# A change to a kernel

A Trainium2 kernel in Tile for eight cores. Each change is traced through the code before it is run; then its result is given, and at the end why.

## The inputs

From the reference program:

~~~python
kernel_name = 'mk_hybrid_d1_jaxref_r8_f5436a'
~~~

The reference program's inputs, by name, type and shape, before any split over the cores:

~~~text
L0_attn_a_x: bfloat16 [1, 2048, 256]
L0_attn_a_w_q: bfloat16 [256, 256]
L0_attn_a_w_k: bfloat16 [256, 256]
L0_attn_a_w_v: bfloat16 [256, 256]
L0_attn_a_w_o: bfloat16 [256, 256]
L0_attn_b_weight_qkv: bfloat16 [768, 256]
L0_attn_b_weight_out: bfloat16 [256, 256]
L0_ffn_SU_ug: bfloat16 [256]
L0_ffn_SU_dp: bfloat16 [1024]
L0_ffn_Wscale_ug: bfloat16 [2048]
L0_ffn_Wscale_dp: bfloat16 [256]
L0_ffn_W_up: bfloat16 [1024, 256]
L0_ffn_W_gate: bfloat16 [1024, 256]
L0_ffn_W_down: bfloat16 [256, 1024]
~~~

## The kernel

This version passes the check below. Lines that stand in the diff are not repeated here, as marked.

~~~python
# ... lines 1 to 16 stand in the diff
        "L0_ffn_W_gate": (ALL, None),
        "L0_ffn_W_down": (ALL, None),
        "L0_ffn_Wscale_dp": (ALL,),
        "L0_attn_b_weight_out": (ALL, None),
    }
def _hadamard(n):
    h = np.array([[1.0]])
    while h.shape[0] < n:
        h = np.block([[h, h], [h, -h]])
    return h
def kernel(tc, ins, outs):
# ... lines 28 to 47 stand in the diff
        pps = st.enter_context(tc.psum_pool(name="pps", bufs=2))
        ppa = st.enter_context(tc.psum_pool(name="ppa", bufs=1))
# ... lines 50 to 77 stand in the diff
        wvb = cp.tile([128, 2, 256], bf, name="wvb")
        wsc = cp.tile([128, 2], bf, name="wsc")
# ... lines 80 to 295 stand in the diff
                nv = nxt[:].rearrange("p (a t k) f -> p a t (k f)", t=2, k=hh)
# ... lines 297 to 334 stand in the diff
~~~

## The check

Each version is built for the chip and then run in the instruction-level simulator with its race detector on. The run must end, and the outputs must be finite and agree with the reference within bounds. A version can fail by a data race, a semaphore race, a deadlock, NaN or inf, wrong values, a read of memory that it has not written, or a refusal by the build. The simulator fills memory that was never written with NaN and refuses most reads of bytes that still belong to an earlier tile. Tile gives a tile its slot at its first write; tiles of one tag take their slots in the order in which the code first writes them, while other ready work may be reordered; a deadlock over slots is found when the kernel is built. The race detector takes semaphore waits and drains, with what follows from them, as order. Queue order serves between TensorE's matmuls and transposes, except in the row-tile case below; on another engine it does not order a compute instruction's write after an earlier compute instruction's read, whatever the distance. It also counts as data races, when nothing orders them, two engines on one PSUM bank and 32-partition quadrant, reads included; two matmuls from different row tiles of one tiling mode into one bank and quadrant; and two Pool instructions in which different Q7 cores both read or both write the same 16 partitions, the cores being counted from each operand's start partition. A wait on an engine's compute instruction covers its earlier compute instructions. Most reads of SBUF or PSUM bytes last written under another tensor's name are refused, padding included.

## Change 1, to the kernel above

~~~diff
--- before.py
+++ after.py
@@ -1,16 +1,18 @@
 import numpy as np
 import ml_dtypes
+from contextlib import ExitStack
 import concourse.bass as bass
 import concourse.tile as tile
 from concourse import mybir
 bf = mybir.dt.bfloat16
 f32 = mybir.dt.float32
-i32 = mybir.dt.int32
 ACT = mybir.ActivationFunctionType
 OP = mybir.AluOpType
+ET = mybir.EngineType
 ALL = ("core_a", "core_b", "hbm")
 GROUPS = [list(range(8))]
 EPS = 1e-5
+KW = 544
 def input_shard_spec():
     return {
         "L0_ffn_W_up": (ALL, None),
@@ -28,20 +30,24 @@
     nc = tc.nc
     out = outs[0]
     x = ins["L0_attn_a_x"]
-    H = _hadamard(128)
-    consts = np.zeros((128, 128 * 3 + 4 + 32), np.float32)
-    consts[:, 0:128] = np.eye(128)
-    consts[:, 128:256] = H
-    consts[:, 256:384] = -H
-    for m in range(4):
-        consts[:, 384 + m] = ((np.arange(128) // 16) % 4 == m) * 0.25
-    consts[:, 388:420] = 1.0
-    ctab = nc.inline_tensor(consts.astype(ml_dtypes.bfloat16), name="ctab")
-    p_ = np.arange(128)[:, None]
-    masks = np.stack([(8 * np.arange(16)[None, :] + c - p_ >= 0) for c in range(8)])
-    mtab = nc.inline_tensor(masks.astype(np.float32).astype(ml_dtypes.bfloat16), name="mtab")
+    b16 = ml_dtypes.bfloat16
+    ctab_np = np.zeros((128, 384 + 64), np.float32)
+    ctab_np[:, 0:128] = np.eye(128)
+    ctab_np[:, 128:256] = _hadamard(128)
+    ctab_np[:, 256:384] = -_hadamard(128)
+    for r in range(2):
+        for i in range(16):
+            ctab_np[64 * r + i, 384 + np.arange(4) * 16 + i] = 1.0
+    ctab = nc.inline_tensor(ctab_np.astype(b16), name="ctab")
+    m4_np = np.stack([((np.arange(128) // 16) % 4 == m) * 0.25 for m in range(4)], 1).astype(np.float32)
+    m4tab = nc.inline_tensor(m4_np, name="m4tab")
+    mt_np = np.zeros((8, 128, 128), np.float32)
+    for c in range(8):
+        for r in range(2):
+            for i in range(16):
+                mt_np[c, 64 * r + i, :] = np.where(8 * i + c - np.arange(128) >= 0, 0.0, -30000.0)
+    mtab = nc.inline_tensor(mt_np.astype(b16), name="mtab")
     pid = nc.sync.partition_id()
-    from contextlib import ExitStack
     with ExitStack() as st:
         cp = st.enter_context(tc.sbuf_pool(name="cp", bufs=1))
         wp = st.enter_context(tc.sbuf_pool(name="wp", bufs=3))
@@ -50,28 +56,30 @@
         ppm = st.enter_context(tc.psum_pool(name="ppm", bufs=2))
         def mm_tile(shape, dtype=f32):
             return ppm.tile(shape, dtype, name="mm", tag="mm")
-        ct = cp.tile([128, 420], bf, name="ct")
+        ct = cp.tile([128, 448], bf, name="ct")
+        m4 = cp.tile([128, 4], f32, name="m4")
+        mT = cp.tile([128, 128], bf, name="mT")
         xo = cp.tile([128, 2, 256], bf, name="xo")
-        xs = [cp.tile([128, 2, 256], bf, name="x%d" % i) for i in range(8)]
+        xr = cp.tile([128, 256], bf, name="xr")
+        xs = [cp.tile([128, 1 if g < 2 else 2, 256], bf, name="x%d" % g) for g in range(5)]
         wq = cp.tile([128, 2, 256], bf, name="wq")
         wk = cp.tile([128, 2, 256], bf, name="wk")
         wv = cp.tile([128, 2, 256], bf, name="wv")
-        msk = cp.tile([128, 16], bf, name="msk")
-        nc.sync.dma_start(out=xo[:], in_=x[0].rearrange("(h i e) d -> i h e d", h=2, e=8)[:, :, bass.ds(pid, 1), :].rearrange("i h e d -> i h (e d)"))
-        xv = x[0].rearrange("(g c p) d -> g p c d", c=2, p=128)
-        nc.scalar.dma_start(out=xs[0][:], in_=xv[0])
-        nc.gpsimd.dma_start(out=ct[:], in_=ctab[:, :])
-        nc.scalar.dma_start(out=wq[:], in_=ins["L0_attn_a_w_q"].rearrange("(c p) f -> p c f", p=128))
-        nc.sync.dma_start(out=wk[:], in_=ins["L0_attn_a_w_k"].rearrange("(c p) f -> p c f", p=128))
-        nc.sync.dma_start(out=wv[:], in_=ins["L0_attn_a_w_v"].rearrange("(c p) f -> p c f", p=128))
-        nc.sync.dma_start(out=msk[:], in_=mtab[bass.ds(pid, 1), :, :].rearrange("e p f -> p (e f)"))
-        for g in range(1, 8):
-            nc.sync.dma_start(out=xs[g][:], in_=xv[g])
-        ident = ct[:, 0:128]
-        Hm = ct[:, 128:256]
-        Hn = ct[:, 256:384]
-        msk4 = ct[:, 384:388]
-        ones32 = ct[:, 388:420]
+        wo = cp.tile([128, 2, 256], bf, name="wo")
+        def wview(name):
+            return ins[name].rearrange("(c p) f -> p c f", p=128)
+        nc.scalar.dma_start(out=xs[0][:], in_=x[0, 0:128, :].rearrange("(c p) d -> p c d", p=128))
+        xov = x[0].rearrange("(h i e) d -> i h e d", h=2, e=8)
+        nc.sync.dma_start(out=xo[:], in_=xov[:, :, bass.ds(pid, 1), :].rearrange("i h e d -> i h (e d)"))
+        nc.scalar.dma_start(out=ct[:], in_=ctab[:, :])
+        nc.scalar.dma_start(out=wk[:], in_=wview("L0_attn_a_w_k"))
+        nc.sync.dma_start(out=wq[:], in_=wview("L0_attn_a_w_q"))
+        nc.sync.dma_start(out=wv[:], in_=wview("L0_attn_a_w_v"))
+        nc.sync.dma_start(out=mT[:], in_=mtab[bass.ds(pid, 1), :, :].rearrange("e p f -> p (e f)"))
+        nc.sync.dma_start(out=xs[1][:], in_=x[0, 128:256, :].rearrange("(c p) d -> p c d", p=128))
+        nc.sync.dma_start(out=xr[:], in_=x[0, 1024:2048, :].rearrange("(e p) d -> e p d", p=128)[bass.ds(pid, 1), :, :].rearrange("e p d -> p (e d)"))
+        for g in range(2, 5):
+            nc.sync.dma_start(out=xs[g][:], in_=x[0, 256 * (g - 1):256 * g, :].rearrange("(c p) d -> p c d", p=128))
         wu = cp.tile([128, 2, 256], bf, name="wu")
         wd = cp.tile([32, 1024], bf, name="wd")
         wob = cp.tile([32, 256], bf, name="wob")
@@ -80,216 +88,201 @@
         wsd = cp.tile([32, 1], bf, name="wsd")
         su = cp.tile([128, 2], bf, name="su")
         sdp = cp.tile([128, 8], bf, name="sdp")
-        wop = cp.tile([128, 4, 256], bf, name="wop")
-        nc.gpsimd.memset(wop[:], 0.0)
-        nc.gpsimd.dma_start(out=wu[:, 0, :], in_=ins["L0_ffn_W_up"][:, :])
-        nc.gpsimd.dma_start(out=wu[:, 1, :], in_=ins["L0_ffn_W_gate"][:, :])
-        nc.gpsimd.dma_start(out=wd[:], in_=ins["L0_ffn_W_down"][:, :])
-        nc.gpsimd.dma_start(out=wob[:], in_=ins["L0_attn_b_weight_out"][:, :])
-        nc.gpsimd.dma_start(out=wvb[:], in_=ins["L0_attn_b_weight_qkv"].rearrange("(t c p) e -> t p c e", t=3, p=128)[2])
+        nc.gpsimd.dma_start(out=m4[:], in_=m4tab[:, :])
+        nc.sync.dma_start(out=wu[:, 0, :], in_=ins["L0_ffn_W_up"][:, :])
+        nc.sync.dma_start(out=wu[:, 1, :], in_=ins["L0_ffn_W_gate"][:, :])
+        nc.sync.dma_start(out=wd[:], in_=ins["L0_ffn_W_down"][:, :])
+        nc.sync.dma_start(out=wob[:], in_=ins["L0_attn_b_weight_out"][:, :])
+        nc.sync.dma_start(out=wvb[:], in_=ins["L0_attn_b_weight_qkv"].rearrange("(t c p) e -> t p c e", t=3, p=128)[2])
         with nc.allow_non_contiguous_dma(reason="small scale vectors"):
             nc.sync.dma_start(out=wsc[:], in_=ins["L0_ffn_Wscale_ug"].rearrange("(g c p) -> p g c", g=2, c=8)[:, :, bass.ds(pid, 1)].rearrange("p g c -> p (g c)"))
-            nc.gpsimd.dma_start(out=wsd[:], in_=ins["L0_ffn_Wscale_dp"].rearrange("(p f) -> p f", f=1))
-            nc.gpsimd.dma_start(out=su[:], in_=ins["L0_ffn_SU_ug"].rearrange("(c p) -> p c", p=128))
-            nc.gpsimd.dma_start(out=sdp[:], in_=ins["L0_ffn_SU_dp"].rearrange("(c p) -> p c", p=128))
-        wov = ins["L0_attn_a_w_o"].rearrange("(s m d) o -> m d s o", m=4, d=16)
-        for m in range(4):
-            r0 = 32 * m + 16 * (m % 2)
-            nc.gpsimd.dma_start(out=wop[r0:r0 + 16, :, :], in_=wov[m])
-        def layernorm_scalars(srcs, nm_needed, tag):
-            n = len(srcs)
-            st_ = wp.tile([128, n, 6], f32, name="st_" + tag, tag="st" + tag)
-            mv = wp.tile([128, n, 2], f32, name="mv_" + tag, tag="mv" + tag)
-            v = wp.tile([128, n], f32, name="v_" + tag, tag="v" + tag)
-            t = wp.tile([128, n], f32, name="t_" + tag, tag="t" + tag)
-            y = wp.tile([128, n], f32, name="y_" + tag, tag="y" + tag)
-            nm = wp.tile([128, n], f32, name="nm_" + tag, tag="nm" + tag)
-            for i, s in enumerate(srcs):
-                nc.vector.bn_stats(st_[:, i, :], s)
-                nc.vector.bn_aggr(mv[:, i, :], st_[:, i, :])
-            nc.vector.tensor_scalar(v[:], mv[:, :, 1], EPS, None, op0=OP.add)
-            nc.vector.tensor_scalar(y[:].bitcast(i32), v[:].bitcast(i32), -0.5, float(0x5F3759DF), op0=OP.mult, op1=OP.add)
-            for _ in range(2):
-                if n == 1:
-                    nc.vector.scalar_tensor_tensor(t[:], y[:], v[:], y[:], op0=OP.mult, op1=OP.mult)
-                else:
-                    nc.vector.tensor_tensor(t[:], y[:], y[:], op=OP.mult)
-                    nc.vector.tensor_tensor(t[:], t[:], v[:], op=OP.mult)
-                nc.vector.tensor_scalar(t[:], t[:], -0.5, 1.5, op0=OP.mult, op1=OP.add)
-                nc.vector.tensor_tensor(y[:], y[:], t[:], op=OP.mult)
-            if nm_needed:
-                nc.vector.tensor_scalar(nm[:], mv[:, :, 0], -1.0, None, op0=OP.mult)
-            return mv, y, nm
-        def transpose_to(dst, src):
+            nc.sync.dma_start(out=wsd[:], in_=ins["L0_ffn_Wscale_dp"].rearrange("(p f) -> p f", f=1))
+            nc.sync.dma_start(out=su[:], in_=ins["L0_ffn_SU_ug"].rearrange("(c p) -> p c", p=128))
+            nc.sync.dma_start(out=sdp[:], in_=ins["L0_ffn_SU_dp"].rearrange("(c p) -> p c", p=128))
+        nc.sync.dma_start(out=wo[:], in_=wview("L0_attn_a_w_o"))
+        ident = ct[:, 0:128]
+        Hm = ct[:, 128:256]
+        Hn = ct[:, 256:384]
+        irep = ct[:, 384:448].rearrange("p (m q) -> p m q", m=4)
+        nhalf = cp.tile([128, 4], f32, name="nhalf")
+        warm = cp.tile([128, 512], bf, name="warm")
+        every = cp.tile([128, 8, 832], bf, name="every")
+        kvl = [cp.tile([128, KW], bf, name="kv%d" % j) for j in range(8)]
+        kvs = cp.tile([128, KW], bf, name="kvs")
+        kvr = cp.tile([128, 8 * KW], bf, name="kvr")
+        qm = [cp.tile([128, 2, 4, 128], bf, name="qm%d" % h) for h in range(2)]
+        og = [cp.tile([128, 8, 256], bf, name="og%d" % b) for b in range(2)]
+        def kt(j, r, hg):
+            if j < 8:
+                return kvl[j][64 * r:64 * r + 64, hg * 128:(hg + 1) * 128]
+            o = (j - 8) * KW
+            return kvr[64 * r:64 * r + 64, o + hg * 128:o + (hg + 1) * 128]
+        def vaug(j, h):
+            t, o = (kvl[j], 0) if j < 8 else (kvr, (j - 8) * KW)
+            return t[:, o + 256 + 17 * h:o + 288 + 17 * h]
+        def ln_stats(src, mv):
+            s6 = wp.tile([128, 6], f32, name="s6")
+            nc.vector.bn_stats(s6[:], src)
+            nc.vector.bn_aggr(mv, s6[:])
+        def ln_rstd(mv, rs, n):
+            ve = wp.tile([128, 4], f32, name="ve")
+            nc.gpsimd.tensor_scalar(ve[:, 0:n], mv[:, 0:n, 1], EPS, 1.0, op0=OP.add, op1=OP.mult)
+            nc.gpsimd.tensor_tensor(rs[:, 0:n], ve[:, 0:n], nhalf[:, 0:n], op=OP.pow)
+        def norm_dve(dst, src, mv, rs, i):
+            nc.vector.tensor_scalar(dst, src, mv[:, i, 0:1], rs[:, i:i + 1], op0=OP.subtract, op1=OP.mult)
+        def transposes(src):
             pt = mm_tile([128, 2, 128], bf)
             for c in range(2):
                 nc.tensor.transpose(pt[:, c, :], src[:, c * 128:(c + 1) * 128], ident)
-            nc.vector.tensor_copy(dst, pt[:])
-        mv, y, nm = layernorm_scalars([xo[:, h, :] for h in range(2)], False, "o")
-        xnoT = cp.tile([128, 2, 2, 128], bf, name="xnoT")
-        for h in range(2):
-            xno = wp.tile([128, 256], bf, name="xno")
-            nc.vector.tensor_scalar(xno[:], xo[:, h, :], mv[:, h, 0:1], y[:, h:h + 1], op0=OP.subtract, op1=OP.mult)
-            transpose_to(xnoT[:, :, h, :], xno)
-        qp = mm_tile([128, 2, 256])
-        for hg in range(2):
+            return pt
+        def kv_mm(xnT):
+            pk = mm_tile([128, 512])
+            for hg in range(2):
+                for c in range(2):
+                    nc.tensor.matmul(pk[:, hg * 128:(hg + 1) * 128], lhsT=wk[:, c, hg * 128:(hg + 1) * 128], rhs=xnT[:, c, :], start=(c == 0), stop=(c == 1))
             for c in range(2):
-                nc.tensor.matmul(qp[:, hg, :], lhsT=wq[:, c, hg * 128:(hg + 1) * 128], rhs=xnoT[:, c, :, :], start=(c == 0), stop=(c == 1))
-        qs = cp.tile([128, 2, 256], bf, name="qs")
-        nc.vector.tensor_copy(qs[:], qp[:])
-        msk4f = cp.tile([128, 4], f32, name="msk4f")
-        nc.vector.tensor_copy(msk4f[:], msk4)
-        qm = [cp.tile([128, 2, 4, 128], bf, name="qm%d" % h) for h in range(2)]
-        for h in range(2):
-            for m in range(4):
-                nc.vector.tensor_scalar(qm[h][:, :, m, :], qs[:, :, h * 128:(h + 1) * 128], msk4f[:, m:m + 1], None, op0=OP.mult)
-        kv = [None] * 16
-        def produce_chunks(js):
-            mv, y, nm = layernorm_scalars([xs[j // 2][:, j % 2, :] for j in js], True, "k")
-            for i, j in enumerate(js):
-                xn = wp.tile([128, 256], bf, name="xn")
-                if j < 2:
-                    nc.vector.tensor_scalar(xn[:], xs[j // 2][:, j % 2, :], mv[:, i, 0:1], y[:, i:i + 1], op0=OP.subtract, op1=OP.mult)
-                else:
-                    nc.gpsimd.tensor_scalar(xn[:], xs[j // 2][:, j % 2, :], nm[:, i:i + 1], y[:, i:i + 1], op0=OP.add, op1=OP.mult)
-                xnT = wp.tile([128, 2, 128], bf, name="xnT")
-                transpose_to(xnT[:], xn)
-                pk = mm_tile([128, 512])
-                for hg in range(2):
-                    for c in range(2):
-                        nc.tensor.matmul(pk[:, hg * 128:(hg + 1) * 128], lhsT=wk[:, c, hg * 128:(hg + 1) * 128], rhs=xnT[:, c, :], start=(c == 0), stop=(c == 1))
-                for c in range(2):
-                    nc.tensor.matmul(pk[:, 256:512], lhsT=xnT[:, c, :], rhs=wv[:, c, :], start=(c == 0), stop=(c == 1))
-                kv[j] = cp.tile([128, 512], bf, name="kv%d" % j)
-                nc.vector.tensor_copy(kv[j][:], pk[:])
-        acc = [None, None]
-        accs = [None, None]
+                nc.tensor.matmul(pk[:, 256:512], lhsT=xnT[:, c, :], rhs=wv[:, c, :], start=(c == 0), stop=(c == 1))
+            return pk
+        acc = [ppa.tile([128, 4, 128], f32, name="acc%d" % b, tag="acc%d" % b) for b in range(2)]
         first = [[True] * 4, [True] * 4]
-        firsts = [[True] * 4, [True] * 4]
-        def attn_start(b):
-            acc[b] = ppa.tile([128, 4, 128], f32, name="acc%d" % b, tag="acc")
-            accs[b] = ppa.tile([128, 4, 128], f32, name="accs%d" % b, tag="accs")
-        def attn_chunk(b, j, last):
+        def make_sets(b, j):
+            n = 128 - max(0, 16 * (j - 8 * b))
+            return [(b, j, (0,)), (b, j, (1,))] if n > 64 else [(b, j, (0, 1))]
+        def emit_scores(s):
+            b, j, hgs = s
             jd = j - 8 * b
             q0 = max(0, 16 * jd)
             n = 128 - q0
-            diag = jd >= 0
-            sets = [[0], [1]] if n > 64 else [[0, 1]]
-            for hgs in sets:
-                ps = pps.tile([128, 2, 512], f32, name="ps", tag="ps")
-                w = len(hgs) * 4 * n
-                for hi, hg in enumerate(hgs):
+            ps = pps.tile([128, 2, 512], f32, name="ps", tag="ps")
+            for hi, hg in enumerate(hgs):
+                ov = [ps[:, r, hi * 4 * n:(hi + 1) * 4 * n].rearrange("p (m q) -> p m q", m=4) for r in range(2)]
+                for r in range(2):
+                    nc.tensor.matmul(ov[r], lhsT=kt(j, r, hg), rhs=qm[b][64 * r:64 * r + 64, hg, :, q0:128], start=True, stop=(jd < 0))
+                if jd >= 0:
                     for r in range(2):
-                        nc.tensor.matmul(
-                            ps[:, r, hi * 4 * n:(hi + 1) * 4 * n].rearrange("p (m q) -> p m q", m=4),
-                            lhsT=kv[j][64 * r:64 * r + 64, hg * 128:(hg + 1) * 128],
-                            rhs=qm[b][64 * r:64 * r + 64, hg, :, q0:128],
-                            start=True, stop=True)
-                pt = wp.tile([128, 2, len(hgs), 4, n], bf, name="pt", tag="pt%d" % (len(hgs) * n), bufs=3)
-                nc.scalar.activation(pt[:].rearrange("p r g m q -> p r (g m q)"), ps[:, :, 0:w], ACT.Exp)
-                if diag:
-                    for r in range(2):
-                        dv = pt[:, r, :, :, 0:16].rearrange("p g m q -> p (g m) q")
-                        nc.gpsimd.tensor_tensor(dv, dv, msk[:, None, :].broadcast_to([128, 4 * len(hgs), 16]), op=OP.mult)
-                for hi, hg in enumerate(hgs):
-                    for r in range(2):
-                        for m in range(4):
-                            h = hg * 8 + r * 4 + m
-                            c0 = 256 + 32 * (h // 2)
-                            nc.tensor.matmul(acc[b][32 * m:32 * m + 32, hg * 2 + r, q0:128], lhsT=kv[j][:, c0:c0 + 32], rhs=pt[:, r, hi, m, :],
-                                             start=first[b][m], stop=last, skip_group_check=True, tile_position=(0, 32 * m))
-                            first[b][m] = False
+                        nc.tensor.matmul(ov[r][:, :, 0:16], lhsT=mT[64 * r:64 * r + 64, :], rhs=irep[64 * r:64 * r + 64, :, :], start=False, stop=True)
+            w = len(hgs) * 4 * n
+            pt = wp.tile([128, 2, 512], bf, name="pt", tag="pt", bufs=4)
+            nc.scalar.activation(pt[:, :, 0:w], ps[:, :, 0:w], ACT.Exp)
+            return pt
+        def emit_pv(s, pt, last):
+            b, j, hgs = s
+            q0 = max(0, 16 * (j - 8 * b))
+            n = 128 - q0
+            for hi, hg in enumerate(hgs):
+                for r in range(2):
                     for m in range(4):
-                        nc.tensor.matmul(accs[b][32 * m:32 * m + 32, hg * 2:hg * 2 + 2, q0:128], lhsT=ones32, rhs=pt[:, :, hi, m, :],
-                                         start=firsts[b][m], stop=last, skip_group_check=True, tile_position=(0, 32 * m))
-                        firsts[b][m] = False
-        x1 = [None, None]
-        og = [cp.tile([128, 8, 256], bf, name="og%d" % b) for b in range(2)]
-        def lnT(src):
-            mv, y, nm = layernorm_scalars([src[:]], False, "t")
-            xn = wp.tile([128, 256], bf, name="xnt")
-            nc.vector.tensor_scalar(xn[:], src[:], mv[:, 0, 0:1], y[:, 0:1], op0=OP.subtract, op1=OP.mult)
-            xT = wp.tile([128, 2, 128], bf, name="xTt")
-            transpose_to(xT[:], xn)
-            return xT
-        def ffn(xr, dst):
-            xT = lnT(xr)
-            a = wp.tile([128, 8, 128], bf, name="a_ffn")
-            for u in range(2):
-                pg = mm_tile([128, 4, 128])
-                pu = mm_tile([128, 4, 128])
-                for i in range(4):
-                    for c in range(2):
-                        nc.tensor.matmul(pg[:, i, :], lhsT=every[:, u * 4 + i, 256 + c * 128:256 + (c + 1) * 128], rhs=xT[:, c, :], start=(c == 0), stop=(c == 1))
-                for i in range(4):
-                    for c in range(2):
-                        nc.tensor.matmul(pu[:, i, :], lhsT=every[:, u * 4 + i, c * 128:(c + 1) * 128], rhs=xT[:, c, :], start=(c == 0), stop=(c == 1))
-                th = wp.tile([128, 4, 128], f32, name="th")
-                nc.scalar.activation(th[:], pg[:], ACT.Tanh, scale=0.5)
-                sg = wp.tile([128, 4, 128], f32, name="sg")
-                nc.vector.scalar_tensor_tensor(sg[:], th[:], 1.0, pg[:], op0=OP.add, op1=OP.mult)
-                nc.vector.scalar_tensor_tensor(a[:, u * 4:u * 4 + 4, :], sg[:], 0.5, pu[:], op0=OP.mult, op1=OP.mult)
-            py = mm_tile([128, 256])
-            for i in range(8):
-                nc.tensor.matmul(py[:], lhsT=a[:, i, :], rhs=every[:, :, 512 + i * 32:512 + (i + 1) * 32], start=(i == 0), stop=(i == 7))
-            nc.vector.tensor_tensor(dst[:], py[:], xr[:], op=OP.add)
-        def tail(b):
-            rec = wp.tile([128, 4, 128], f32, name="rec")
-            nc.vector.reciprocal(rec[:], accs[b][:])
-            on = wp.tile([128, 4, 128], bf, name="on")
-            nc.vector.tensor_tensor(on[:], acc[b][:], rec[:], op=OP.mult)
-            py = mm_tile([128, 256])
-            for s in range(4):
-                nc.tensor.matmul(py[:], lhsT=on[:, s, :], rhs=wop[:, s, :], start=(s == 0), stop=(s == 3))
-            xa = wp.tile([128, 256], f32, name="xa")
-            nc.vector.tensor_tensor(xa[:], py[:], xo[:, b, :], op=OP.add)
-            xb = wp.tile([128, 256], f32, name="xb")
-            ffn(xa, xb)
-            xT = lnT(xb)
-            py = mm_tile([128, 256])
-            for c in range(2):
-                nc.tensor.matmul(py[:], lhsT=xT[:, c, :], rhs=every[:, :, 768 + c * 32:768 + (c + 1) * 32], start=(c == 0), stop=(c == 1))
-            xc = wp.tile([128, 256], f32, name="xc")
-            nc.vector.tensor_tensor(xc[:], py[:], xb[:], op=OP.add)
-            xd = wp.tile([128, 256], bf, name="xd")
-            ffn(xc, xd)
-            with tc.collective(replica_groups=GROUPS, shared_outs=[og[b][:]], sems=1) as cc:
+                        h = hg * 8 + r * 4 + m
+                        o = (hi * 4 + m) * n
+                        nc.tensor.matmul(acc[b][32 * m:32 * m + 32, hg * 2 + r, q0:128], lhsT=vaug(j, h), rhs=pt[:, r, o:o + n],
+                                         start=first[b][m], stop=last, skip_group_check=True, tile_position=(0, 32 * m))
+                        first[b][m] = False
+        def produce(j, src, dst, rs_pack=None):
+            if rs_pack is None:
+                mv = wp.tile([128, 1, 2], f32, name="mvk")
+                rs = wp.tile([128, 1], f32, name="rsk")
+                ln_stats(src, mv[:, 0, :])
+                ln_rstd(mv, rs, 1)
+                i = 0
+            else:
+                mv, rs, i = rs_pack
+            xn = wp.tile([128, 256], bf, name="xnk")
+            if j == 0:
+                norm_dve(xn[:], src, mv, rs, i)
+            else:
+                nm = wp.tile([128, 1], f32, name="nmk")
+                nc.gpsimd.tensor_scalar(nm[:], mv[:, i, 0:1], -1.0, 0.0, op0=OP.mult, op1=OP.add)
+                nc.gpsimd.tensor_scalar(xn[:], src, nm[:], rs[:, i:i + 1], op0=OP.add, op1=OP.mult)
+            nc.gpsimd.memset(dst[:, 256:KW], 1.0)
+            yield
+            pt = transposes(xn)
+            xnT = wp.tile([128, 2, 128], bf, name="xnTk")
+            nc.vector.tensor_copy(xnT[:], pt[:])
+            yield
+            pk = kv_mm(xnT)
+            nc.vector.tensor_copy(dst[:, 0:256], pk[:, 0:256])
+            nc.vector.tensor_copy(dst[:, 256:528].rearrange("p (h a) -> p h a", a=17)[:, :, 0:16], pk[:, 256:512].rearrange("p (h a) -> p h a", a=16))
+            yield
+        def chunk_src(j):
+            if j < 2:
+                return xs[j][:, 0, :]
+            return xs[2 + (j - 2) // 2][:, j % 2, :]
+        def bcast(dst, src):
+            with tc.collective(replica_groups=GROUPS, shared_outs=[dst], sems=1) as cc:
                 (recv,) = cc.sems
-                inc = cc.remote_dma_broadcast_einops(og[b][:], xd[:], remote_sem=recv, repeat="R p f -> S p R f")
-                cc.wait_inc(recv, inc, acquire=[og[b][:]])
-            nc.sync.dma_start(out=out[0].rearrange("(h i e) d -> h i (e d)", h=2, e=8)[b], in_=og[b][:].rearrange("p e f -> p (e f)"))
-        every = cp.tile([128, 8, 832], bf, name="every")
-        def weights():
+                inc = cc.remote_dma_broadcast_einops(dst, src, remote_sem=recv, repeat="R p f -> S p R f")
+                cc.wait_inc(recv, inc, acquire=[dst])
+        def gen_chunks():
+            for js in ((1, "r"), (2, 3), (4, 5), (6, 7)):
+                mv = wp.tile([128, 2, 2], f32, name="mvp")
+                rs = wp.tile([128, 2], f32, name="rsp")
+                srcs = [xr[:] if j == "r" else chunk_src(j) for j in js]
+                for i, s in enumerate(srcs):
+                    ln_stats(s, mv[:, i, :])
+                ln_rstd(mv, rs, 2)
+                for i, j in enumerate(js):
+                    yield from produce(99 if j == "r" else j, srcs[i], kvs if j == "r" else kvl[j], (mv, rs, i))
+                    if j == "r":
+                        bcast(kvr[:, 0:8 * KW].rearrange("p (r f) -> p r f", r=8), kvs[:])
+        def gen_q1():
+            yield from q_half(1)
+        def q_half(h):
+            mv = wp.tile([128, 1, 2], f32, name="mvq")
+            rs = wp.tile([128, 1], f32, name="rsq")
+            ln_stats(xo[:, h, :], mv[:, 0, :])
+            ln_rstd(mv, rs, 1)
+            xn = wp.tile([128, 256], bf, name="xnq")
+            norm_dve(xn[:], xo[:, h, :], mv, rs, 0)
+            yield
+            pt = transposes(xn)
+            xnT = wp.tile([128, 2, 128], bf, name="xnTq")
+            nc.vector.tensor_copy(xnT[:], pt[:])
+            yield
+            qp = mm_tile([128, 2, 128])
+            for hg in range(2):
+                for c in range(2):
+                    nc.tensor.matmul(qp[:, hg, :], lhsT=wq[:, c, hg * 128:(hg + 1) * 128], rhs=xnT[:, c, :], start=(c == 0), stop=(c == 1))
+            for m in range(4):
+                if m % 2 == 0 or h == 1:
+                    nc.vector.tensor_scalar(qm[h][:, :, m, :], qp[:], m4[:, m:m + 1], None, op0=OP.mult)
+                else:
+                    nc.scalar.activation(qm[h][:, :, m, :], qp[:], ACT.Copy, scale=m4[:, m:m + 1])
+            yield
+        def gen_weights():
             wsh = cp.tile([128, 832], bf, name="wsh")
             dg = wp.tile([128, 2, 128], bf, name="dg")
             wscf = wp.tile([128, 2], f32, name="wscf")
             nc.gpsimd.tensor_scalar(wscf[:], wsc[:], 1.0 / 16, 0.0, op0=OP.mult, op1=OP.add)
             for g in range(2):
                 nc.gpsimd.tensor_scalar(dg[:, g, :], ident, wscf[:, g:g + 1], 0.0, op0=OP.mult, op1=OP.add)
+            suf = wp.tile([128, 2], f32, name="suf")
+            nc.gpsimd.tensor_scalar(suf[:], su[:], 1.0, 0.0, op0=OP.mult, op1=OP.add)
+            dgd = wp.tile([32, 32], bf, name="dgd")
+            wsdf = wp.tile([32, 1], f32, name="wsdf")
+            nc.gpsimd.tensor_scalar(wsdf[:], wsd[:], 1.0 / 32, 0.0, op0=OP.mult, op1=OP.add)
+            nc.gpsimd.tensor_scalar(dgd[:], ident[0:32, 0:32], wsdf[:, 0:1], 0.0, op0=OP.mult, op1=OP.add)
+            yield
             pt = mm_tile([128, 2, 2, 128])
             for g in range(2):
                 for hf in range(2):
                     nc.tensor.matmul(pt[:, g, hf, :], lhsT=wu[:, g, hf * 128:(hf + 1) * 128], rhs=dg[:, g, :], start=True, stop=True)
             T = wp.tile([128, 2, 2, 128], bf, name="Tug")
             nc.vector.tensor_copy(T[:], pt[:])
+            yield
             ph = mm_tile([128, 2, 2, 128])
             for hf in range(2):
                 nc.tensor.matmul(ph[:, :, hf, :], lhsT=Hm, rhs=T[:, :, 0, :], start=True, stop=False)
                 nc.tensor.matmul(ph[:, :, hf, :], lhsT=(Hm if hf == 0 else Hn), rhs=T[:, :, 1, :], start=False, stop=True)
-            suf = wp.tile([128, 2], f32, name="suf")
-            nc.gpsimd.tensor_scalar(suf[:], su[:], 1.0, 0.0, op0=OP.mult, op1=OP.add)
             wug = wsh[:, 0:512].rearrange("p (g h i) -> p g h i", g=2, h=2)
             for hf in range(2):
                 nc.vector.tensor_scalar(wug[:, :, hf, :], ph[:, :, hf, :], suf[:, hf:hf + 1], None, op0=OP.mult)
-            dgd = wp.tile([32, 32], bf, name="dgd")
-            wsdf = wp.tile([32, 1], f32, name="wsdf")
-            nc.gpsimd.tensor_scalar(wsdf[:], wsd[:], 1.0 / 32, 0.0, op0=OP.mult, op1=OP.add)
-            nc.gpsimd.tensor_scalar(dgd[:], ident[0:32, 0:32], wsdf[:, 0:1], 0.0, op0=OP.mult, op1=OP.add)
+            yield
             pd = mm_tile([128, 8, 32])
             for bb in range(8):
                 nc.tensor.matmul(pd[:, bb, :], lhsT=wd[:, bb * 128:(bb + 1) * 128], rhs=dgd[:], start=True, stop=True)
             cur = wp.tile([128, 8, 32], f32, name="bf0")
             nc.vector.tensor_copy(cur[:], pd[:])
+            yield
             for si, hh in enumerate((1, 2, 4)):
                 nxt = wp.tile([128, 8, 32], bf if hh == 4 else f32, name="bfs%d" % si)
                 cv = cur[:].rearrange("p (a t k) f -> p a t (k f)", t=2, k=hh)
@@ -297,38 +290,143 @@
                 nc.gpsimd.tensor_tensor(nv[:, :, 0, :], cv[:, :, 0, :], cv[:, :, 1, :], op=OP.add)
                 nc.gpsimd.tensor_tensor(nv[:, :, 1, :], cv[:, :, 0, :], cv[:, :, 1, :], op=OP.subtract)
                 cur = nxt
-            pd2 = mm_tile([128, 8, 32])
-            nc.tensor.matmul(pd2[:], lhsT=Hm, rhs=cur[:], start=True, stop=True)
-            nc.vector.tensor_tensor(wsh[:, 512:768].rearrange("p (a o) -> p a o", a=8), pd2[:], sdp[:, :, None].broadcast_to([128, 8, 32]), op=OP.mult)
+            yield
             pw = mm_tile([128, 2, 32])
             for c in range(2):
                 nc.tensor.matmul(pw[:, c, :], lhsT=wob[:, c * 128:(c + 1) * 128], rhs=ident[0:32, 0:32], start=True, stop=True)
             wobT = wp.tile([128, 2, 32], bf, name="wobT")
             nc.vector.tensor_copy(wobT[:], pw[:])
+            yield
             pw2 = mm_tile([128, 2, 32])
             for eh in range(2):
                 for c in range(2):
                     nc.tensor.matmul(pw2[:, eh, :], lhsT=wvb[:, c, eh * 128:(eh + 1) * 128], rhs=wobT[:, c, :], start=(c == 0), stop=(c == 1))
             nc.vector.tensor_copy(wsh[:, 768:832].rearrange("p (a o) -> p a o", a=2), pw2[:])
-            with tc.collective(replica_groups=GROUPS, shared_outs=[every[:]], sems=1) as cc:
-                (recv,) = cc.sems
-                inc = cc.remote_dma_broadcast_einops(every[:], wsh[:], remote_sem=recv, repeat="R p f -> S p R f")
-                cc.wait_inc(recv, inc, acquire=[every[:]])
-        produce_chunks([0, 1])
-        produce_chunks([2, 3])
-        attn_start(0)
-        attn_chunk(0, 0, False)
-        attn_chunk(0, 1, False)
-        weights()
-        produce_chunks([4, 5, 6, 7])
-        for j in range(2, 8):
-            attn_chunk(0, j, j == 7)
-        produce_chunks([8, 9, 10, 11])
-        tail(0)
-        attn_start(1)
-        for j in range(0, 8):
-            attn_chunk(1, j, False)
-        produce_chunks([12, 13, 14, 15])
-        for j in range(8, 16):
-            attn_chunk(1, j, j == 15)
-        tail(1)
+            yield
+            yield
+            pd2 = mm_tile([128, 8, 32])
+            nc.tensor.matmul(pd2[:], lhsT=Hm, rhs=cur[:], start=True, stop=True)
+            nc.vector.tensor_tensor(wsh[:, 512:768].rearrange("p (a o) -> p a o", a=8), pd2[:], sdp[:, :, None].broadcast_to([128, 8, 32]), op=OP.mult)
+            yield
+            bcast(every[:], wsh[:])
+        def lnT(src):
+            mv = wp.tile([128, 1, 2], f32, name="mvt")
+            rs = wp.tile([128, 1], f32, name="rst")
+            ln_stats(src[:], mv[:, 0, :])
+            ln_rstd(mv, rs, 1)
+            yield
+            xn = wp.tile([128, 256], bf, name="xnt")
+            norm_dve(xn[:], src[:], mv, rs, 0)
+            yield
+            pt = transposes(xn)
+            xT = wp.tile([128, 2, 128], bf, name="xTt")
+            nc.vector.tensor_copy(xT[:], pt[:])
+            yield
+            return xT
+        def ffn(xin, dst, tail2):
+            xT = yield from lnT(xin)
+            a = wp.tile([128, 8, 128], bf, name="a_ffn")
+            nu = 4 if tail2 else 2
+            w = 8 // nu
+            def gu(u):
+                pg = mm_tile([128, 4, 128])
+                pu = ppa.tile([128, 4, 128], f32, name="pu", tag="acc0") if not tail2 else mm_tile([128, 4, 128])
+                for i in range(w):
+                    for c in range(2):
+                        nc.tensor.matmul(pg[:, i, :], lhsT=every[:, u * w + i, 256 + c * 128:256 + (c + 1) * 128], rhs=xT[:, c, :], start=(c == 0), stop=(c == 1))
+                for i in range(w):
+                    for c in range(2):
+                        nc.tensor.matmul(pu[:, i, :], lhsT=every[:, u * w + i, c * 128:(c + 1) * 128], rhs=xT[:, c, :], start=(c == 0), stop=(c == 1))
+                return pg, pu
+            for u in range(nu):
+                pg, pu = gu(u)
+                th = wp.tile([128, 4, 128], f32, name="th")
+                sg = wp.tile([128, 4, 128], f32, name="sg")
+                nc.scalar.activation(th[:, 0:w, :], pg[:, 0:w, :], ACT.Tanh, scale=0.5)
+                if not tail2:
+                    yield
+                nc.vector.scalar_tensor_tensor(sg[:, 0:w, :], th[:, 0:w, :], 1.0, pg[:, 0:w, :], op0=OP.add, op1=OP.mult)
+                nc.vector.scalar_tensor_tensor(a[:, u * w:u * w + w, :], sg[:, 0:w, :], 0.5, pu[:, 0:w, :], op0=OP.mult, op1=OP.mult)
+                yield
+            py = mm_tile([128, 256])
+            for i in range(8):
+                nc.tensor.matmul(py[:], lhsT=a[:, i, :], rhs=every[:, :, 512 + i * 32:512 + (i + 1) * 32], start=(i == 0), stop=(i == 7))
+            nc.vector.tensor_tensor(dst[:], py[:], xin[:], op=OP.add)
+            yield
+        def gen_tail(b):
+            t2 = b == 1
+            oc = wp.tile([128, 4, 128], bf, name="oc")
+            if t2:
+                nc.vector.tensor_copy(oc[:, 0:2, :], acc[b][:, 0:2, :])
+                nc.scalar.activation(oc[:, 2:4, :], acc[b][:, 2:4, :], ACT.Copy)
+            else:
+                nc.vector.tensor_copy(oc[:], acc[b][:])
+            yield
+            pt = mm_tile([128, 16, 32], bf)
+            for s in range(4):
+                nc.tensor.transpose(pt[:, 4 * s:4 * s + 4, :].rearrange("p a b -> p (a b)"), oc[:, s, :], ident)
+            rec = wp.tile([128, 16], f32, name="rec")
+            nc.vector.reciprocal(rec[:], pt[:, :, 16])
+            on = wp.tile([128, 256], bf, name="on")
+            nc.vector.tensor_tensor(on[:].rearrange("p (h d) -> p h d", d=16), pt[:, :, 0:16], rec[:, :, None].broadcast_to([128, 16, 16]), op=OP.mult)
+            yield
+            pt = transposes(on)
+            onT = wp.tile([128, 2, 128], bf, name="onT")
+            nc.vector.tensor_copy(onT[:], pt[:])
+            yield
+            py = mm_tile([128, 256])
+            for c in range(2):
+                nc.tensor.matmul(py[:], lhsT=onT[:, c, :], rhs=wo[:, c, :], start=(c == 0), stop=(c == 1))
+            xa = wp.tile([128, 256], f32, name="xa")
+            nc.vector.tensor_tensor(xa[:], py[:], xo[:, b, :], op=OP.add)
+            yield
+            xb = wp.tile([128, 256], f32, name="xb")
+            yield from ffn(xa, xb, t2)
+            xT = yield from lnT(xb)
+            py = mm_tile([128, 256])
+            for c in range(2):
+                nc.tensor.matmul(py[:], lhsT=xT[:, c, :], rhs=every[:, :, 768 + c * 32:768 + (c + 1) * 32], start=(c == 0), stop=(c == 1))
+            xc = wp.tile([128, 256], f32, name="xc")
+            nc.vector.tensor_tensor(xc[:], py[:], xb[:], op=OP.add)
+            yield
+            xd = wp.tile([128, 256], bf, name="xd")
+            yield from ffn(xc, xd, t2)
+            bcast(og[b][:], xd[:])
+            nc.sync.dma_start(out=out[0].rearrange("(h i e) d -> h i (e d)", h=2, e=8)[b], in_=og[b][:].rearrange("p e f -> p (e f)"))
+        with tc.manual_schedule(engines={ET.PE, ET.Activation, ET.DVE, ET.Pool}):
+            nc.vector.memset(warm[:], 0.0)
+            nc.gpsimd.memset(nhalf[:], -0.5)
+            wps = mm_tile([128, 512])
+            for _ in range(14):
+                nc.tensor.matmul(wps[:], lhsT=warm[:, 0:128], rhs=warm[:], start=True, stop=True)
+            g0 = produce(0, chunk_src(0), kvl[0])
+            gq = q_half(0)
+            for _ in range(3):
+                next(g0, None)
+                next(gq, None)
+            order = [(0, 0), (0, 1), (1, 0), (0, 2), (0, 3), (1, 1), (0, 4), (0, 5), (0, 6), (0, 7)]
+            order += [(1, j) for j in range(2, 16)]
+            sets = [s for o in order for s in make_sets(*o)]
+            lastset = {b: max(i for i, s in enumerate(sets) if s[0] == b) for b in range(2)}
+            bg = [gen_chunks(), gen_q1()]
+            pts = {}
+            pts[0] = emit_scores(sets[0])
+            pts[1] = emit_scores(sets[1])
+            def run_bg():
+                for g in list(bg):
+                    try:
+                        next(g)
+                    except StopIteration:
+                        bg.remove(g)
+            for i, s in enumerate(sets):
+                run_bg()
+                if i == 2:
+                    bg.append(gen_weights())
+                if i + 2 < len(sets):
+                    pts[i + 2] = emit_scores(sets[i + 2])
+                emit_pv(s, pts.pop(i), i == lastset[s[0]])
+                if i == lastset[0]:
+                    bg.append(gen_tail(0))
+            bg.append(gen_tail(1))
+            while bg:
+                run_bg()
~~~

### Trace

Step 1. Hunks in the diff's order.
- Header: adds `ExitStack`, `ET`, `KW = 544`; drops `i32`.
- Tables: `ctab` [128, 448] with `irep` at 384:448, `m4tab` [128, 4] f32, `mtab` [8, 128, 128] additive mask.
- Loads: `xs` becomes five tiles (two of one chunk, three of two chunks); `xr` holds the core's own second-half chunk; `wo` replaces `wop`; most queues move to sync.
- Tiles: `every`, `kvl[0..7]` [128, 544], `kvs`, `kvr` [128, 4352], `qm`, `og`, all from `cp`.
- Helpers: `kt`, `vaug`, Pool `pow` for rstd, `acc0`/`acc1` PSUM tags, `emit_scores`, `emit_pv`.
- Generators: `produce`, `gen_chunks`, `q_half`, `gen_weights`, `lnT`, `ffn`, `gen_tail`, advanced step by step.
- Driver: `tc.manual_schedule` over four engines, with `order`, `sets`, `bg`, `run_bg`.

Step 2. PSUM space. `pps` has two slots of [128, 2, 512] f32, 4 KiB each, so 4 banks. `ppa` has tags `acc0` and `acc1`, one bank each, bufs 1. `ppm` has two one-bank slots. 4 + 2 + 2 = 8 banks, which is all there are. The sum fits.

Step 3. Index ranges. `vaug(j, h)` takes columns `o + 256 + 17 * h` to `o + 288 + 17 * h`; at h = 15 that is 511 to 543, inside 544. For j = 15 the offset is 7 * 544 = 3808, and 3808 + 543 = 4351, inside 4352. The 17-column view covers 256:528 = 272 = 16 * 17. The columns not copied hold 1.0 from `nc.gpsimd.memset(dst[:, 256:KW], 1.0)`, so the denominator column and the trailing pad are written. These ranges are closed.

Step 4. Mask matmul. `mT[64r:64r+64, :]` against `irep[64r:64r+64]` gives a contraction over 64 rows, of which 16 are nonzero. Row i of mT carries -30000 where key exceeds query. The result lands on `ov[r][:, :, 0:16]`, with `start=False` after the score matmul of the same r, which wrote and thus set those columns. The two row tiles write different banks, since r is the 512-f32 axis of `ps`. Between the two hgs of a joint set only `start=True` on disjoint columns comes in, and hg 0 is finished by then. This holds up.

Step 5. Engine legality. Pool takes `tensor_scalar` and `tensor_tensor` on SBUF tiles only; `pk`, `qp`, `pt`, `pg` and `pu` are read by VectorE or ScalarE. That matches the rule in the Trainium skill's "PSUM — Partial Sum Buffer" that GpSimd cannot touch PSUM. `scalar_tensor_tensor` has one PSUM tensor input per call (`pg`, then `pu`). Nothing illegal appears here.

Step 6. Prologue of the driver. `g0 = produce(0, ...)` is advanced three times. `produce` has three yields: after norm and memset, after the transposes and copy, and after `kv_mm` with the copies into `dst[:, 0:256]` and the V columns. So `kvl[0]` is complete. `gq` likewise has three yields, so `qm[0]` is complete. `pts[0]` and `pts[1]` then use j = 0 only, if `sets[0]` and `sets[1]` are both (0, 0).

Step 7. The list `sets`. For (0, 0), n = 128 > 64 gives two sets, indices 0 and 1. For (0, 1), n = 112 gives two, indices 2 and 3. (1, 0) gives 4 and 5; (0, 2) gives 6 and 7; (0, 3) 8 and 9; (1, 1) 10 and 11; (0, 4) to (0, 7) one each, 12 to 15. (1, 2) to (1, 7) take 16 to 27, (1, 8) to (1, 11) take 28 to 35, (1, 12) to (1, 15) take 36 to 39. So `lastset[0]` = 15 and there are 40 sets.

Step 8. Does each chunk exist before its scores are emitted? `run_bg` calls `next(g)` once for each generator. In `gen_chunks` each `yield from produce(...)` gives three yields, so each chunk takes three rounds. Order is 1, r, 2, 3, 4, 5, 6, 7. Chunk 1 takes rounds i = 0, 1, 2; r takes 3 to 5; chunk 2 takes 6 to 8; chunk 3 takes 9 to 11; chunk 7 takes 21 to 23.

First trip, i = 0: `run_bg()` brings chunk 1 only to its first yield, so `xn` and the `memset` of `kvl[1][:, 256:544]` are traced. Then `pts[i + 2] = emit_scores(sets[i + 2])` emits set 2 = (0, 1, (0,)). That reads `lhsT=kt(1, r, 0)`, which is `kvl[1][64 * r:64 * r + 64, 0:128]`. Its only writer is `nc.vector.tensor_copy(dst[:, 0:256], pk[:, 0:256])`, traced at i = 2.

The read precedes its write in the code, so Tile sees a write after a read, not a read after a write; the later copy would wait for the matmul. No other line writes those columns.

Step 9. Middle trip, i = 4: set 6 = (0, 2, (0,)) is emitted, reading `kvl[2]`. Chunk 2 starts only at i = 6, so no byte of `kvl[2]` has been written and the tile has no slot yet. i = 13: set 15 = (0, 7) reads `kvl[7]`, first touched at i = 21. The lag is general. Last trips: set 28 = (1, 8) is emitted at i = 26, while the broadcast into `kvr` is traced at i = 6, so the remote half comes in time.

Step 10. Could `manual_schedule` move the producer ahead? Its builder code is not printed. An access is bound by its place in the traced code, and no manual dependency is added, so nothing in print turns the read into a later one.

Step 11. Other places, briefly. `qm[1]` finishes at i = 2 and set 4 = (1, 0) is emitted at i = 2 after `run_bg()`, in time. `gen_tail(0)` begins at i = 16 and reaches its first `gu` at i = 23; `gen_chunks` comes earlier in that round for its last PSUM tile and ends at i = 24, so the `pg` held over a yield meets no third `mm` user. `pu` on tag `acc0` follows the copy `oc` of `acc[0]`. The weights' broadcast is traced before i = 20, ahead of `every`'s first reader.

Step 12. Weighing. The fault met first is the score matmul of set 2 at i = 0, on columns 0:128 of `kvl[1]`; it is certain on every schedule. The reads of `kvl[2]` to `kvl[7]` follow it, with not even a slot behind them. The forecast is a read of memory that was never written. A build refusal or deadlock over the slotless `kvl[2]` is the nearest alternative, and NaN from the filled bytes the next.

Verdict before the run: it reads memory that it has not written, or goes out of bounds (chance of passing: 4 in 100).

### Result

The version read memory that it had not written, or went out of bounds.

~~~text
concourse.bass_interp.WorkerFailure: Worker process crashed during simulation: 1 (exit code 1), 2 (exit code 1), 3 (exit code 1), 4 (exit code 1), 5 (exit code 1), 6 (exit code 1), 7 (exit code 1), 8 (exit code 1)
Worker 1 raised RuntimeError: Attempt to read data for sbuf tensor kv1_160 (id: 32) accessed memory that's uninitialized
(The other workers' errors are in this exception's `raised`, and on stderr.)
~~~

## Trying a fix

Step 8 found this fault. The message's `kv1_160` is `kvl[1]`: at i = 0 set 2 reads columns 0:128 through `kt(1, r, 0)`, while `produce` writes them at i = 2. Step 9's reads of `kvl[2]` to `kvl[7]` are the same slip; every local chunk must be traced before its scores.

~~~diff
--- before.py
+++ after.py
@@ -178,4 +178,5 @@
                                          start=first[b][m], stop=last, skip_group_check=True, tile_position=(0, 32 * m))
                         first[b][m] = False
+        made = set()
         def produce(j, src, dst, rs_pack=None):
             if rs_pack is None:
@@ -203,4 +204,5 @@
             nc.vector.tensor_copy(dst[:, 0:256], pk[:, 0:256])
             nc.vector.tensor_copy(dst[:, 256:528].rearrange("p (h a) -> p h a", a=17)[:, :, 0:16], pk[:, 256:512].rearrange("p (h a) -> p h a", a=16))
+            made.add(j)
             yield
         def chunk_src(j):
@@ -409,5 +411,6 @@
             sets = [s for o in order for s in make_sets(*o)]
             lastset = {b: max(i for i, s in enumerate(sets) if s[0] == b) for b in range(2)}
-            bg = [gen_chunks(), gen_q1()]
+            chunks = gen_chunks()
+            bg = [chunks, gen_q1()]
             pts = {}
             pts[0] = emit_scores(sets[0])
@@ -423,4 +426,6 @@
                 if i == 2:
                     bg.append(gen_weights())
+                while i + 2 < len(sets) and sets[i + 2][1] < 8 and sets[i + 2][1] not in made:
+                    next(chunks)
                 if i + 2 < len(sets):
                     pts[i + 2] = emit_scores(sets[i + 2])
~~~

The loop adds ten steps of `gen_chunks`: two each at i = 0, 4, 12 and 13, one each at 6 and 11. With fourteen rounds that makes the 24 steps of eight chunks, so each local chunk precedes its scores. The broadcast moves to i = 4, and no `mm` tile is held over these steps. No space is added. The remaining risk is a fault in the tails or collectives that the early crash hid; passing is more likely than not. Chance of passing: 77 in 100.

The patched version passed the check.

The run confirms that tracing each local chunk before its scores ends the uninitialized reads, with no later fault behind them; it was not run on a chip. This cures the fault and adds no waits beyond the data's own. It gives up some of the one-step-per-trip interleaving, in six trips. The guard checks neither `kvr` nor `qm[1]`: `qm[1]` still rests on the round count, and `kvr` on chunk 2 coming before chunk 8 in `order`, so a changed `order` could need it there too.

## Why change 1 failed

The deciding rule is Tile's, which tracks dependencies by the order in which the code makes its accesses: a read traced before its write becomes a write after a read, so the copy waits for the matmul. Before the change, straight-line calls protected these lines: `produce_chunks([0, 1])` stood ahead of `attn_chunk(0, 0, False)`. A chip (not run) would be harmed: the same order multiplies stale SBUF bytes as keys and gives wrong scores.

The trace in hindsight. The forecast was right, and by the real cause. Step 8 decided it: one `run_bg()` per trip against three yields per chunk. Recounted, its rounds, the 40 sets and `lastset[0]` = 15 hold.

Step 10 rested on the unprinted `manual_schedule`; the result settles that it does not move the producer ahead. The build refusal or deadlock that step 12 held open over the slotless `kvl[2]` did not come: simulation began. The later reads in step 9 are the same fault, and the patched version's guard on `made` removes them.

To carry over. When straight-line producer and consumer code becomes generators advanced one step per trip, count for each consumer the trip in which its producer's last write is traced. A prefetch such as `emit_scores(sets[i + 2])` brings the read earlier still.
